# A change to a kernel

A Trainium2 kernel in raw Bass. Each change is traced through the code before it is run; then its result is given, and at the end why.

## The inputs

The reference program's inputs, by name, type and shape:

~~~text
x: float32 [3125, 256]
src: int32 [53125]
dst: int32 [53125]
L0_gnn_W: float32 [256, 256]
L0_gnn_b: float32 [256]
L0_gnn_alpha: float32 [1]
L0_mix_w_qkv: float32 [256, 768]
L0_mix_b_qkv: float32 [768]
L0_mix_kln_g: float32 [32]
L0_mix_kln_b: float32 [32]
L0_mix_vln_g: float32 [32]
L0_mix_vln_b: float32 [32]
L0_mix_w1: float32 [256, 256]
L0_mix_b1: float32 [256]
L0_mix_w2: float32 [256, 256]
L0_mix_b2: float32 [256]
L0_ffn_Wr: float32 [256, 8]
L0_ffn_br: float32 [8]
L0_ffn_W1: float32 [8, 256, 256]
L0_ffn_b1: float32 [8, 256]
L0_ffn_g1: float32 [8, 256]
L0_ffn_be1: float32 [8, 256]
L0_ffn_m1: float32 [8, 256]
L0_ffn_v1: float32 [8, 256]
L0_ffn_W2: float32 [8, 256, 256]
L0_ffn_b2: float32 [8, 256]
L0_ffn_g2: float32 [8, 256]
L0_ffn_be2: float32 [8, 256]
L0_ffn_m2: float32 [8, 256]
L0_ffn_v2: float32 [8, 256]
L0_ffn_Wo: float32 [8, 256, 256]
L0_ffn_bo: float32 [8, 256]
~~~

## The kernel

This version passes the check below. Parts that the changes do not touch are left out, as marked.

~~~python
import numpy as np
import concourse.bass as bass
from concourse import mybir
from contextlib import ExitStack
N, D, E = 3125, 256, 53125
P = 112
NT = 28
NP = P * NT
TG = 4
NG = NT // TG
GN = TG * P
LAST = N - (NT - 1) * P
EXP = 8
HC = 32
NH2 = 2 * D // HC
EP, EC, ECP = 125, 425, 432
CH = 24
# ... lines 18 to 26 stand in the diff
WS = WIN // 128
US = 8
SCALE = 2048.0
# ... lines 30 to 35 left out
def build(nc, x_d, edges_d, wffn_d, bn_d, wsm_d, col_d, row_d, bo_d, out_d):
    f32, f32r, f16, i32 = mybir.dt.float32, mybir.dt.float32r, mybir.dt.float16, mybir.dt.int32
    ACT = mybir.ActivationFunctionType
    ALU = mybir.AluOpType
    AX = mybir.AxisListType.X
    ds = bass.ds
    table_d = nc.dram_tensor("table_d", [NP, 2 * D], f16).ap()
    xc_d = nc.dram_tensor("xc_d", [NP, D], f32).ap()
    self_d = nc.dram_tensor("self_d", [NP, D], f32).ap()
    xnT_d = nc.dram_tensor("xnT_d", [NT, 128, 4 * P], f32).ap()
    cnt_d = nc.dram_tensor("cnt_d", [2, NP], f32).ap()
    ctx = ExitStack()
    with ctx:
        def sb(name, shape, dt, where=ctx):
            return where.enter_context(nc.sbuf_tensor(name, shape, dt))
# ... lines 51 to 53 left out
        win = sb("win", [128, NT, WS, 2], i32)
# ... lines 55 to 57 left out
        ident = sb("ident", [128, 128], f32)
        tbase = sb("tbase", [128, NT], f32)
# ... lines 60 to 63 left out
        bnsc = sb("bnsc", [128, 2, EXP, 2], f32)
        bnbi = sb("bnbi", [128, 2, EXP, 2], f32)
# ... lines 66 to 68 left out
        ro = sb("ro", [P, NT], f32)
# ... lines 70 to 78 stand in the diff
        ags = sb("ags", [P, TG, D], f32)
        pro = ExitStack()
        x_all = sb("x_all", [P, NT, D], f32, pro)
        edg = sb("edg", [EP, EC, 2], i32, pro)
# ... lines 83 to 85 left out
        xT = sb("xT", [128, XT, 2, 2, P], f32r, pro)
        sb("xT_rest", [128, 2 * (CA + CB) * CH - 2 * XT * 4 * P + 8], f16, pro)
        xn = sb("xn", [P, NT, D], f32, pro)
# ... lines 89 to 92 left out
        posn = sb("posn", [EP, EC], f32, pro)
        viol = sb("viol", [EP, EC], f32, pro)
        wsm = sb("wsm", [128, 2, SW], f32, pro)
        pro_small = dict(
            col=[128, 6], rowv=[128, RW], bn=[128, 2, 5, EXP, 2], bntmp=[128, 2, EXP, 2],
            nxt=[EP, 2], vs=[EP, 2], cnt_ab=[2 * CA, 2 * CB], cnt_t=[NT, 2, P], tot=[NT, 2], ltri=[NT, NT],
# ... lines 99 to 105 stand in the diff
        for k, s in pro_small.items():
            T[k] = sb("p_" + k, s, i32 if k == "nxt" else f32, pro)
# ... lines 108 to 111 left out
        def pair_buf(n):
            if n < TB_SLOTS:
# ... lines 114 to 119 stand in the diff
        fb_d = sb("fb_d", [EP, 1], f32, pro)
        fb_w = sb("fb_w", [EP, 3, NT], f32, pro)
# ... lines 122 to 152 left out
        h1 = sb("h1", [128, 2, 2, GN], f32r)
# ... lines 154 to 160 stand in the diff
        AGG = B[6]
        MP = B[7][:P, 0:D]
        MT = B[7][:, D:D + 2 * P]
        ML = B[7][:P, D + 2 * P:D + 2 * P + TG * EXP]
        S = {n: sem(n) for n in (
# ... lines 166 to 175 stand in the diff
            "g_ps g_act g_hi g_lo r_ps r_lg r_max r_sub r_exp r_sum w_ready xg_in bs_in0 bs_in1 row_added bs_used "
# ... lines 177 to 180 left out
        def after(eng, name, value):
            if not isinstance(value, int) or value > 0:
                eng.wait_ge(S[name], value + 1 if name in FROM_ONE else value)
        def settle(eng):
            eng.sem_inc(S["settled"], 1)
# ... lines 186 to 202 left out
        @block.sync
# ... lines 204 to 210 stand in the diff
            sp.dma_start(T["rowv"][:, :], row_d.to_broadcast([128, RW])).then_inc(S["row_in"], 16)
# ... lines 212 to 214 left out
            sp.wait_ge(S["consts"], 1)
# ... lines 216 to 221 stand in the diff
                             T["cnt_ab"][r:2 * CA:2, CB * r:CB * r + CB]).then_inc(S["cnt_out"], 16)
# ... lines 223 to 242 stand in the diff
                sp.dma_start(bs[:, k, 1, :], self_d[ds(t * P, P), :]).then_inc(S[f"bs_in{k}"], 16)
            def load_xg(q):
                settle(sp)
                sp.dma_start(xg[:, :, :, :, :].rearrange("p t h c n -> p t (h c n)").bitcast(f32),
                             xnT_d[ds(q * TG, TG), :, :].rearrange("t p n -> p t n")).then_inc(S["xg_in"], 16)
            sp.sem_inc(S["out_sent"], 1)
# ... lines 249 to 278 left out
        def _(pool):
            n = [0]
            def link(ins):
                n[0] += 1
                ins.then_inc(S["pool_link"], 1)
                pool.wait_ge(S["pool_link"], n[0])
# ... lines 285 to 311 left out
            pool.tensor_scalar(T["a1"][:, 2:3], T["rowv"][:P, R_A:R_A + 1], -1.0, -1.0, ALU.mult, ALU.add)
            link(pool.tensor_scalar(T["a1"][:, 1:2], T["rowv"][:P, R_A:R_A + 1], -1.0, 1.0, ALU.mult, ALU.add))
# ... lines 314 to 316 left out
            def gather_unit(t, u):
                for s in range(US):
                    pool.indirect_dma_start(
                        G[:, u, s, :], None, table_d,
# ... lines 321 to 327 stand in the diff
            for n_pair in range(NT // 2):
                pool.wait_ge(S["tb_ready"], n_pair + 1)
# ... lines 330 to 342 stand in the diff
                        .then_inc(S["fb_idx"], 1)
                    pool.wait_ge(S["fb_idx"], j + 1)
                    settle(pool)
                    pool.indirect_dma_start(fb_g[:, :], None, table_d,
                                            bass.IndirectOffsetOnAxis(ap=fb_e[:, 0:1], axis=0))\
                        .then_inc(S["fb_gath"], 16)
                pool.wait_ge(S["fb_scaled"], NT)
                pool.dma_start(self_d.rearrange("(t p) d -> p t d", p=P), x_all[:, :, :], accum_op=ALU.add)\
                    .then_inc(S["fb_add"], 16)
                pool.wait_ge(S["fb_add"], 16)
                pool.wait_ge(S["fb_neg"], 1)
                pool.dma_start(xc_d.rearrange("(t p) d -> p t d", p=P), x_all[:, :, :], accum_op=ALU.add)\
# ... lines 355 to 361 stand in the diff
            act.wait_ge(S["consts"], 2)
            for i in range(4):
                act.wait_ge(S["ln_var"], 7 * i + 7)
                act.activation(T["rstd"][:, 7 * i:7 * i + 7], T["mv"][:, 7 * i:7 * i + 7, 1], ACT.Sqrt,
                               bias=epsc[:P, :]).then_inc(S["ln_std"], 1)
                act.wait_ge(S["ln_ready"], i + 1)
                with act.Fori(7 * i, 7 * i + 7) as t:
                    act.activation(xn[:, ds(t, 1), :], x_all[:, ds(t, 1), :], ACT.Identity,
                                   bias=T["nmr"][:, ds(t, 1)], scale=T["rstd"][:, ds(t, 1)])\
# ... lines 371 to 384 left out
            act.wait_ge(S["dinv_sb"], 1)
# ... lines 386 to 388 left out
            act.activation(wkv[:, 0, :, :], wsm[:, :, O_KV:O_KV + 512], ACT.Copy).then_inc(S["wrest_hi"], 1)
# ... lines 390 to 446 stand in the diff
            act.sem_inc(S["pro_over"], 1)
            act.wait_ge(S["pro_over"], 3)
            act.wait_ge(S["fb_over"], 1)
            for k in range(XT):
                act.wait_ge(S[f"xT_out{k}"], 16 * (NT // XT))
# ... lines 452 to 482 left out
            def agg_high(q, t):
                after(act, "mp_ps", q * 8 + t if t else q * 8 - 4)
                act.wait_ge(S["mt_ps"], (mt_count(q, A_AT[t]) if t else a0_count(q)) + 1)
                act.activation(aT[:, 0, :, :], mt_of(q, t).rearrange("p (c n) -> p c n", c=2), ACT.Copy)\
                    .then_inc(S["mt_hi"], 1)
# ... lines 488 to 506 left out
            weights_high(0)
# ... lines 508 to 530 stand in the diff
                if prepare:
                    agg_high(q, 0)
# ... lines 533 to 575 left out
        def _(dve):
            n = [0]
            def link(ins):
                n[0] += 1
                ins.then_inc(S["dve_link"], 1)
                dve.wait_ge(S["dve_link"], n[0])
# ... lines 582 to 595 left out
            def one_hots(c, k):
                after(dve, "one_free", c - 1)
                for one, iota, m, i in ((oneA, iotaA, CA, 0), (oneB, iotaB, CB, 1)):
                    dve.tensor_tensor(one[:, k, :, :, :],
                                      iota[:, :, :].rearrange("p (o m) h -> p o m h", o=1)
# ... lines 601 to 607 stand in the diff
            dve.memset(ab_f[:, :, EC:ECP], -1.0)
            link(dve.tensor_copy(ab_f[:, :, 0:EC], ab_i[:, :, :]))
# ... lines 610 to 625 left out
            bnv = T["bn"]
            dve.tensor_scalar(T["bntmp"][:, :, :, :], bnv[:, :, 4, :, :], BN_EPS, None, ALU.add).then_inc(S["bn_v"], 1)
            with dve.Fori(2, NCH // 2 - 1) as i:
# ... lines 629 to 647 stand in the diff
                link(dve.reduce_sum(T["gm"][:, c, :], wv, axis=AX))
                link(dve.tensor_scalar(T["gm"][:, c, :], T["gm"][:, c, :], -1.0 / HC, None, ALU.mult))
                ins = dve.tensor_tensor(wv, wv, bc_in(T["gm"][:, c, :], HC), ALU.add)
# ... lines 651 to 663 left out
            link(dve.tensor_scalar(T["deg"][:, :], CNT[:P, 128:128 + NT], 1.0, None, ALU.add))
            dve.tensor_scalar(T["deg"][:, :], T["deg"][:, :], 1.0, None, ALU.max).then_inc(S["deg_sb"], 1)
# ... lines 666 to 677 left out
            def table_low(n):
                dve.wait_ge(S["xs_hi"], n + 1)
                buf = pair_buf(n)
                for m in range(2):
                    t = n * 2 + m
                    ins = dve.scalar_tensor_tensor(out=buf[:, m, 1, :], in0=xn[:, t, :], scalar=T["dS"][:, t:t + 1],
                                                   in1=buf[:, m, 0, :], op0=ALU.mult, op1=ALU.subtract)
# ... lines 685 to 690 stand in the diff
            dve.tensor_tensor(bkvs[32:33, :], T["bkv"][32:33, :], T["sq"][32:33, :], ALU.subtract)\
                .then_inc(S["wrest_lo"], 1)
# ... lines 693 to 735 stand in the diff
                    dve.wait_ge(S["dl_ready"], t + 1)
                after(dve, "unit_done", t * 2 + (half - 1))
                dve.tensor_tensor(oh[:, half, :, :], iota_rep[:, :, :], bc_out(dl[:, half * US:half * US + US], P),
                                  ALU.is_equal).then_inc(S["oh_ready"], 1)
            def agg_sum(t, dst):
                dve.wait_ge(S["alo_ready"], t + 1)
# ... lines 742 to 763 stand in the diff
                    .then_inc(S["wrest_lo"], 1)
            dve.wait_ge(S["kv_sum"], NT + 1)
# ... lines 766 to 777 left out
            for b in range(4):
                w = slice(32 * b, 32 * b + 32)
# ... lines 780 to 825 stand in the diff
                c = slice(128 * h, 128 * h + 128)
                dve.tensor_tensor(T["rT"][:, h, c], T["rT"][:, h, c], ident[:, :], ALU.add).then_inc(S["rT_sb"], 1)
# ... lines 828 to 854 left out
            def agg_own(q, t, src):
                if t == 0:
                    after(dve, "mt_ps", mt_count(q - 1, A_AT[3]) + 1)
                else:
                    dve.wait_ge(S["mt_ps"], (mt_count(q, A_AT[t - 1]) if t > 1 else a0_count(q)) + 1)
                dve.wait_ge(S[f"bs_in{t % 2}"], q * 64 + (t // 2 * 32 + 32))
                dve.wait_ge(S["agg_evac"], q * TG + (t + 2))
                dve.scalar_tensor_tensor(out=ag2[:, :], in0=bs[:, t % 2, 1, :], scalar=ro[:, ds(q * TG + t, 1)],
                                         in1=src, op0=ALU.mult, op1=ALU.add).then_inc(S["ag_ready"], 1)
                dve.tensor_tensor(bs[:, t % 2, 0, :], bs[:, t % 2, 0, :], brow[:, :], ALU.add)\
                    .then_inc(S["row_added"], 1)
            def agg_add(q, t):
                after(dve, "ag_ready", q * TG + t)
                agg_sum(q * TG + t, ag1[:, :])
                agg_own(q, t, ag1[:, :])
            def agg_cut(q, t):
                dve.wait_ge(S["mt_hi"], q * 8 + (t + 1))
                dve.tensor_tensor(aT[:, 1, :, :], mt_of(q, t).rearrange("p (c n) -> p c n", c=2),
                                  aT[:, 0, :, :].bitcast(f32), ALU.subtract).then_inc(S["mt_lo"], 1)
# ... lines 874 to 919 left out
            def add_expert(g, e):
                for t in range(TG):
# ... lines 922 to 930 left out
                    dve.scalar_tensor_tensor(out=acc[:, t, :], in0=YP[t], scalar=wn[:, t, e:e + 1],
                                             in1=xb[:, t, :] if e == 0 else acc[:, t, :],
                                             op0=ALU.mult, op1=ALU.add).then_inc(S["y_used"], 1)
            agg_own(0, 0, ags[:, 0, :])
            agg_cut(0, 0)
# ... lines 936 to 959 stand in the diff
# ... lines 960 to 1018 left out
        def _(pe):
# ... lines 1020 to 1040 left out
            pe.matmul(MSC[0:1, M_ST:M_ST + NT], T["tot"][:, 0:1], T["ltri"][:, :], start=True, stop=True)\
# ... lines 1042 to 1086 stand in the diff
                if half == 0:
                    pe.wait_ge(S["agg_evac"], t + 1)
                for s in range(US):
# ... lines 1090 to 1121 stand in the diff
                pe.matmul(TRP[h][:, 0:D], T["kvs"][:, h, :], wsm[:, h, O_WQ:O_WQ + D], start=True, stop=True)
# ... lines 1123 to 1250 left out
            def bias(g, t, last):
                small_bank(mt_count(g, W_AT - last) + 1, g * 8 + (4 + t))
# ... lines 1253 to 1269 stand in the diff
                    agg_transpose(q, 0)
# ... lines 1271 to 1342 left out
~~~

## The check

Each version is built for the chip and then run in the instruction-level simulator with its race detector on. The run must end, and the outputs must be finite and agree with the reference within bounds. A version can fail by a data race, a semaphore race, a deadlock, NaN or inf, wrong values, a read of memory that it has not written, or a refusal by the build. The simulator fills memory that was never written with NaN and refuses most reads of bytes that still belong to an earlier tile.

## Change 1, to the kernel above

~~~diff
--- before.py
+++ after.py
@@ -18,9 +18,11 @@
 NCH = ECP // CH
 CA, CB = NP // 64, 64
 WIN = 2048
-KV_PEEL, KV_BODY, KV_LOOP = 4, 8, 2
-KV_REST = KV_PEEL + KV_BODY * KV_LOOP
-UNIT_TURNS = (2, 6)
+UNIT_TURNS = {3: (0, 0), 7: (0, 1), 10: (1, 0), 14: (1, 1), 17: (2, 0), 20: (2, 1), 24: (3, 0)}
+HOT_TURNS = {1: (0, 0), 2: (0, 1), 5: (1, 0), 9: (1, 1), 12: (2, 0), 16: (2, 1), 19: (3, 0), 22: (3, 1)}
+EVAC_TURNS = {9: 0, 16: 1, 22: 2}
+CHECK_TURN = 16
+KVB = 3
 XT = 4
 TB_SLOTS = 7
 CONSTS = 16
@@ -70,9 +72,6 @@
         br_b = sb("br_b", [P, EXP], f32)
         epsc = sb("epsc", [128, 1], f32)
         flag = sb("flag", [1, 1], i32)
-        starts = sb("starts", [1, NT], i32)
-        stbc = sb("stbc", [128, NT], f32)
-        iotaP = sb("iotaP", [128, P], f32)
         alo = sb("alo", [P, D], f32)
         apl = sb("apl", [P, 1], f32)
         brow = sb("brow", [P, D], f32)
@@ -99,7 +98,7 @@
             ones=[128, 128], stf=[1, NT], deg=[P, NT], dinv=[P, NT], dS=[P, NT],
             bst=[P, 7, 6], mv=[P, NT, 2], rstd=[P, NT], nmr=[P, NT], a1=[P, 3],
             gm=[128, 2, NH2], gb=[33, NH2], bkv=[33, 512], one33=[33, P],
-            vsum=[P, D], sq=[P, 512], s2=[P, 2, NH2], kvn=[P, 2, 514], xc=[P, 2, D],
+            vsum=[P, D], sq=[P, 512], s2=[P, 2, 2, NH2], kvn=[P, KVB, 514],
             kvs=[128, 2, 128], kvt=[128, 2, 2, 128], rT=[128, 2, D], rb=[128, 2],
         )
         T = {}
@@ -114,6 +113,9 @@
                 return tb16[:, n, :, :, :]
             i = 2 * (n - TB_SLOTS)
             return G[:P, i // US, i % US:i % US + 2, :].rearrange("p m (h d) -> p m h d", h=2)
+        starts = sb("starts", [1, NT], i32, pro)
+        stbc = sb("stbc", [128, NT], f32, pro)
+        iotaP = sb("iotaP", [128, P], f32, pro)
         fb_e = sb("fb_e", [EP, 2], i32, pro)
         fb_g = sb("fb_g", [EP, 2 * D], f16, pro)
         fb_o = sb("fb_o", [EP, P], f16, pro)
@@ -154,7 +156,7 @@
         h2 = sb("h2", [128, 2, 2, GN], f32r)
         B = [ctx.enter_context(nc.psum_tensor(f"bank{i}", [128, 512], f32)) for i in range(8)]
         TRP = [B[0], B[1]]
-        KVP = [B[2], B[3]]
+        KVP = [B[2], B[3], B[5]]
         KA, KS, CNT, MSC = B[4], B[5], B[6], B[7]
         H1P, H2P = [B[0], B[1]], [B[2], B[3]]
         YP = [B[4][:P, 0:D], B[4][:P, D:2 * D], B[5][:P, 0:D], B[5][:P, D:2 * D]]
@@ -166,10 +168,10 @@
             "edges_in nxt_in x_in0 x_in1 x_in2 x_in3 wsm_in col_in row_in bn_in bo_in w_in0 w_in1 w_in2 w_in3 w_in4 w_in5 w_in6 w_in7 "
             "settled consts pool_link dve_link dve_loop_link "
             "ln_var ln_std ln_ready xn_ready one_ready one_free cnt_ps cnt_sb cnt_out cnt_in tot_sb cntT_ps "
-            "start_ps starts_sb stf_sb flag_ps flag_sb deg_sb deg_sqrt dinv_sb xc_out "
-            "xs_hi tb_ready tb_out own_out win_in "
+            "start_ps starts_sb stf_sb vs_ready flag_ps flag_sb deg_sb deg_sqrt dinv_sb xc_out "
+            "xs_hi tb_ready tb_out own_out win_in0 win_in1 win_in2 win_in3 "
             "wkv_ready wrest_hi wrest_lo w_hi w_lo bn_v bn_sd bn_ready rT_ps rT_sb wm_ps wm_hi wm_lo pro_over "
-            "xc_ready tr_ps xT_hi xT_lo xT_out0 xT_out1 xT_out2 xT_out3 kv_ps sq_ready s2_ready sd_ready kn_ready v_added kv_sum kvs_sb "
+            "tr_ps xT_hi xT_lo xT_out0 xT_out1 xT_out2 xT_out3 kv_ps sq_ready s2_ready sd_ready kn_ready v_added kv_sum kvs_sb "
             "fb_zero fb_link fb_wt fb_idx fb_gath fb_oh fb_mm fb_sum fb_res fb_scaled fb_add fb_neg fb_over "
             "gath0 gath1 dl_ready unit_done oh_ready agg_evac alo_ready ag_ready "
             "mt_ps mt_hi mt_lo mp_ps mp_free st_ready var_ready std_ready rs_ready nmr_ready xn2_ready "
@@ -204,7 +206,8 @@
         def _(sp):
             e3 = edges_d.rearrange("(p j) two -> p j two", p=EP)
             xv = x_d.rearrange("(t p) d -> p t d", p=P)
-            sp.dma_start(edg[:, :, :], e3).then_inc(S["edges_in"], 16)
+            for r in (slice(0, 120), slice(120, EP)):
+                sp.dma_start(edg[r, :, :], e3[r, :, :]).then_inc(S["edges_in"], 16)
             for i in range(4):
                 sp.dma_start(x_all[:, 7 * i:7 * i + 7, :], xv[:, 7 * i:7 * i + 7, :]).then_inc(S[f"x_in{i}"], 16)
             sp.dma_start(T["nxt"][0:EP - 1, :], e3[1:EP, 0, :]).then_inc(S["nxt_in"], 16)
@@ -216,6 +219,13 @@
             for t in range(TG):
                 sp.dma_start(bo4[EXP * t:EXP * t + EXP, t, :], bo_d).then_inc(S["bo_in"], 16)
             sp.dma_start(wst[:, :, :, :], wffn_d[:, 0, :, :, :]).then_inc(S["w_in0"], 16)
+            for i in range(4):
+                sp.wait_ge(S["xn_ready"], 7 * i + 7)
+                sp.dma_start(self_d.rearrange("(t p) d -> p t d", p=P)[:, 7 * i:7 * i + 7, :],
+                             xn[:, 7 * i:7 * i + 7, :]).then_inc(S["own_out"], 16)
+                if i == 0:
+                    sp.dma_start(xc_d.rearrange("(a b) d -> a (b d)", a=64),
+                                 x_d.rearrange("(a b) d -> a (b d)", a=64)).then_inc(S["xc_out"], 16)
             sp.wait_ge(S["cnt_sb"], 1)
             for r in range(2):
                 sp.dma_start(cnt_d[r, :].rearrange("(a b) -> a b", b=CB),
@@ -223,20 +233,20 @@
             sp.wait_ge(S["cnt_out"], 32)
             sp.dma_start(T["cnt_t"][:, :, :], cnt_d.rearrange("r (t p) -> t r p", p=P)).then_inc(S["cnt_in"], 16)
             ef = edges_d.rearrange("e two -> (e two)")
+            def load_window(t):
+                after(sp, f"win_in{t % 4}", t // 4 * 16)
+                v = sp.value_load(starts[0:1, t:t + 1], min_val=0, max_val=E - WIN)
+                sp.dma_start(win[:, t, :, :].rearrange("p s two -> p (s two)"),
+                             ef[ds(v * 2, 2 * WIN)].rearrange("(p k) -> p k", p=128)).then_inc(S[f"win_in{t % 4}"], 16)
             sp.wait_ge(S["starts_sb"], 1)
-            with sp.Fori(0, NT) as t:
-                v = sp.value_load(starts[0:1, ds(t, 1)], min_val=0, max_val=E - WIN)
-                sp.dma_start(win[:, ds(t, 1), :, :].rearrange("p o s two -> p o (s two)"),
-                             ef[ds(v * 2, 2 * WIN)].rearrange("(p o k) -> p o k", p=128, o=1))\
-                    .then_inc(S["win_in"], 16)
-                sp.wait_ge(S["win_in"], (t + 1) * 16)
-                settle(sp)
-            for i in range(4):
-                sp.wait_ge(S["xn_ready"], 7 * i + 7)
-                sp.dma_start(self_d.rearrange("(t p) d -> p t d", p=P)[:, 7 * i:7 * i + 7, :],
-                             xn[:, 7 * i:7 * i + 7, :]).then_inc(S["own_out"], 16)
-            sp.dma_start(xc_d.rearrange("(a b) d -> a (b d)", a=64), x_d.rearrange("(a b) d -> a (b d)", a=64))\
-                .then_inc(S["xc_out"], 16)
+            for t in range(4):
+                load_window(t)
+            for t in range(NT):
+                sp.wait_ge(S["xT_lo"], t + 1)
+                sp.dma_start(xnT_d[t, :, :], xT[:, t % XT, :, :, :].rearrange("p h c n -> p (h c n)").bitcast(f32))\
+                    .then_inc(S[f"xT_out{t % XT}"], 16)
+                if t + 4 < NT:
+                    load_window(t + 4)
             def load_base(t, k):
                 settle(sp)
                 sp.dma_start(bs[:, k, 0, :], xc_d[ds(t * P, P), :]).then_inc(S[f"bs_in{k}"], 16)
@@ -321,7 +331,7 @@
                         bass.IndirectOffsetOnAxis(ap=win[:, t, u * US + s, 0:1], axis=0),
                     ).then_inc(S[f"gath{u}"], 16)
             def tile_gathers(t):
-                pool.wait_ge(S["win_in"], (t + 1) * 16)
+                pool.wait_ge(S[f"win_in{t % 4}"], (t // 4 + 1) * 16)
                 for u in range(2):
                     after(pool, "unit_done", t * 2 - 1 + u)
                     gather_unit(t, u)
@@ -330,13 +340,13 @@
                 pool.dma_start(table_d[n_pair * (2 * P):(n_pair + 1) * (2 * P), :].rearrange("(m p) d -> p m d", p=P),
                                pair_buf(n_pair).rearrange("p m h d -> p m (h d)")).then_inc(S["tb_out"], 16)
             pool.wait_ge(S["tb_out"], 16 * (NT // 2))
-            for t in range(TG):
+            for t in range(2):
                 tile_gathers(t)
-            pool.wait_ge(S["own_out"], 16 * 4)
-            pool.wait_ge(S["xc_out"], 16)
             pool.wait_ge(S["flag_sb"], 1)
             needed = pool.value_load(flag[0:1, 0:1], min_val=0, max_val=1)
             with pool.If(needed > 0):
+                pool.wait_ge(S["own_out"], 16 * 4)
+                pool.wait_ge(S["xc_out"], 16)
                 with pool.Fori(0, EC) as j:
                     pool.wait_ge(S["fb_mm"], j * NT + 1)
                     pool.tensor_copy(fb_e[:, :], edg[:, ds(j, 1), :].rearrange("p o two -> p (o two)"))\
@@ -355,7 +365,7 @@
                     .then_inc(S["fb_add"], 16)
                 pool.wait_ge(S["fb_add"], 32)
             pool.sem_inc(S["fb_over"], 1)
-            for t in range(TG, NT):
+            for t in range(2, NT):
                 tile_gathers(t)
         @block.scalar
         def _(act):
@@ -390,57 +400,37 @@
             act.activation(T["sq"][0:33, :].bitcast(f32r), T["bkv"][:, :], ACT.Copy).then_inc(S["wrest_hi"], 1)
             act.activation(bkvs[0:32, :], T["bkv"][0:32, :], ACT.Copy).then_inc(S["wrest_hi"], 1)
             act.activation(onesr[:, :], T["one33"][:, :], ACT.Copy).then_inc(S["wrest_hi"], 1)
-            def kv_copy(t, k):
-                after(act, "tr_ps", t - 1)
-                act.activation(T["xc"][:, k % 2:k % 2 + 1, :], xn[:, ds(t, 1), :], ACT.Copy).then_inc(S["xc_ready"], 1)
-            def kv_high(t, k, i):
+            def kv_high(t):
                 act.wait_ge(S["tr_ps"], t + 1)
                 after(act, "kv_ps", t - (XT - 1))
-                after(act, f"xT_out{k}", i * 16)
-                act.activation(xT[:, k, 0, :, :], TRP[k % 2][:, 0:2 * P].rearrange("p (c n) -> p c n", c=2), ACT.Copy)\
+                after(act, f"xT_out{t % XT}", t // XT * 16)
+                act.activation(xT[:, t % XT, 0, :, :], TRP[t % 2][:, 0:2 * P].rearrange("p (c n) -> p c n", c=2), ACT.Copy)\
                     .then_inc(S["xT_hi"], 1)
-            def kv_square(t, k):
+            def kv_square(t):
                 act.wait_ge(S["kv_ps"], t + 1)
                 after(act, "s2_ready", t)
-                act.activation(T["sq"][:, :], KVP[k % 2][:P, :], ACT.Square).then_inc(S["sq_ready"], 1)
-                act.wait_ge(S["xT_lo"], t + 1)
-                act.dma_start(xnT_d[ds(t, 1), :, :].rearrange("o p n -> p o n"),
-                              xT[:, k, :, :, :].rearrange("p (o h) c n -> p o (h c n)", o=1).bitcast(f32))\
-                    .then_inc(S[f"xT_out{k}"], 16)
+                act.activation(T["sq"][:, :], KVP[t % KVB][:P, :], ACT.Square).then_inc(S["sq_ready"], 1)
             def kv_deviation(t):
                 act.wait_ge(S["s2_ready"], t + 1)
-                after(act, "kn_ready", t)
-                act.activation(T["s2"][:, 1, :], T["s2"][:, 0, :], ACT.Sqrt, bias=epsc[:P, :], scale=1.0 / HC)\
-                    .then_inc(S["sd_ready"], 1)
-            def kv_turn(t, k, i):
-                const = isinstance(t, int)
-                if not const or 2 <= t < NT + 2:
-                    kv_deviation(t - 2)
-                if not const or t + 1 < NT:
-                    kv_copy(t + 1, (k + 1) % XT)
-                if not const or t < NT:
-                    kv_high(t, k, i)
-                if not const or 1 <= t < NT + 1:
-                    kv_square(t - 1, (k - 1) % XT)
+                after(act, "kn_ready", t - 1)
+                act.activation(T["s2"][:, t % 2, 1, :], T["s2"][:, t % 2, 0, :], ACT.Sqrt, bias=epsc[:P, :],
+                               scale=1.0 / HC).then_inc(S["sd_ready"], 1)
             def agg_low(t):
                 act.wait_ge(S["unit_done"], t * 2 + 2)
                 act.wait_ge(S["agg_evac"], t + 1)
                 act.activation(alo[:, :], AGG[:P, D:2 * D], ACT.Copy, scale=rd[:, ds(t, 1)])\
                     .then_inc(S["alo_ready"], 1)
-            kv_copy(0, 0)
-            for t in range(KV_PEEL):
-                kv_turn(t, t % XT, t // XT)
-            with act.Fori(0, KV_LOOP) as j:
-                for m in range(KV_BODY):
-                    kv_turn(j * KV_BODY + (KV_PEEL + m), (KV_PEEL + m) % XT, j * (KV_BODY // XT) + (KV_PEEL + m) // XT)
-                agg_low(j)
-            for t in range(KV_REST, NT + 2):
-                kv_turn(t, t % XT, t // XT)
-                if t == KV_REST + KV_BODY - 1:
-                    agg_low(KV_LOOP)
+            for t in range(NT + 2):
+                if t < NT:
+                    kv_high(t)
+                if t >= 2:
+                    kv_deviation(t - 2)
+                if t in EVAC_TURNS:
+                    agg_low(EVAC_TURNS[t])
+                if 1 <= t <= NT:
+                    kv_square(t - 1)
             for w, o, m in ((wgT, O_WT, D), (w2s, O_W2, D), (wrs, O_WR, EXP)):
                 act.activation(w[:, 0, :, :], wsm[:, :, o:o + m], ACT.Copy).then_inc(S["wrest_hi"], 1)
-            agg_low(KV_LOOP + 1)
             act.wait_ge(S["wm_ps"], 1)
             for c in range(2):
                 act.activation(wms[:, 0, c, :], KVP[c][:, 0:D], ACT.Copy).then_inc(S["wm_hi"], 1)
@@ -508,23 +498,25 @@
             agg_high(0, 0)
             mlp(0)
             for t in range(TG):
-                if t < TG - 1:
+                if t < 2:
                     agg_high(0, t + 1)
                 deviation(0, t)
                 norm(0, t)
+                if t == 2:
+                    agg_low(TG - 1)
+                    agg_high(0, 3)
                 load_weights(t + 3)
                 for e in ((), (1,), (2,), (3, 4))[t]:
                     weights_high(e)
             load_weights(7)
             for t in range(TG):
                 x2_high(0, t)
-                if t == 0:
-                    agg_low(TG)
             weights_high(5)
             weights_high(6)
             expert_relu(0, 0, 0)
             expert_high(0, 0, 0)
             softmax(0)
+            agg_low(TG)
             weights_high(7)
             def group(g, prepare, ahead):
                 q = g + 1
@@ -601,7 +593,7 @@
                                       .to_broadcast([EP, CH // 2, m, 2]),
                                       ab_f[:, i, ds(c * CH, CH)].rearrange("p (j o h) -> p j o h", o=1, h=2)
                                       .to_broadcast([EP, CH // 2, m, 2]), ALU.is_equal).then_inc(S["one_ready"], 1)
-            dve.wait_ge(S["edges_in"], 16)
+            dve.wait_ge(S["edges_in"], 32)
             dst = edg[:, :, 1]
             dve.tensor_scalar(ab_i[:, 0, :], dst, 6, None, ALU.logical_shift_right)
             link(dve.tensor_scalar(ab_i[:, 1, :], dst, 63, None, ALU.bitwise_and))
@@ -629,19 +621,6 @@
                 one_hots(i * 2 + 1, 1)
                 one_hots(i * 2 + 2, 0)
             one_hots(NCH - 1, 1)
-            dve.wait_ge(S["nxt_in"], 16)
-            link(dve.memset(viol[:, :], 0.0))
-            dve.tensor_tensor(viol[:, 0:EC - 1], edg[:, 0:EC - 1, 1], edg[:, 1:EC, 1], ALU.is_gt)
-            link(dve.tensor_tensor(viol[0:EP - 1, EC - 1:EC], edg[0:EP - 1, EC - 1, 1:2], T["nxt"][0:EP - 1, 1:2],
-                                   ALU.is_gt))
-            link(dve.reduce_sum(T["vs"][:, 0:1], viol[:, :], axis=AX))
-            dve.wait_ge(S["bn_sd"], 1)
-            link(dve.reciprocal(T["bntmp"][:, :, :, :], T["bntmp"][:, :, :, :]))
-            link(dve.tensor_tensor(bnsc[:, :, :, :], T["bntmp"][:, :, :, :], bnv[:, :, 1, :, :], ALU.mult))
-            link(dve.tensor_tensor(T["bntmp"][:, :, :, :], bnv[:, :, 0, :, :], bnv[:, :, 3, :, :], ALU.subtract))
-            link(dve.tensor_tensor(T["bntmp"][:, :, :, :], T["bntmp"][:, :, :, :], bnsc[:, :, :, :], ALU.mult))
-            dve.tensor_tensor(bnbi[:, :, :, :], T["bntmp"][:, :, :, :], bnv[:, :, 2, :, :], ALU.add)\
-                .then_inc(S["bn_ready"], 1)
             dve.wait_ge(S["wsm_in"], 16)
             for c in range(2):
                 wv = wsm[:, c, O_KV:O_KV + 512].rearrange("p (h d) -> p h d", d=HC)
@@ -685,6 +664,12 @@
                 ins.then_inc(S["tb_ready"], 1)
             for pair in range(NT // 2):
                 table_low(pair)
+            dve.wait_ge(S["nxt_in"], 16)
+            link(dve.memset(viol[:, :], 0.0))
+            dve.tensor_tensor(viol[:, 0:EC - 1], edg[:, 0:EC - 1, 1], edg[:, 1:EC, 1], ALU.is_gt)
+            link(dve.tensor_tensor(viol[0:EP - 1, EC - 1:EC], edg[0:EP - 1, EC - 1, 1:2], T["nxt"][0:EP - 1, 1:2],
+                                   ALU.is_gt))
+            dve.reduce_sum(T["vs"][:, 0:1], viol[:, :], axis=AX).then_inc(S["vs_ready"], 1)
             dve.wait_ge(S["wrest_hi"], 4)
             dve.tensor_tensor(wkv[:, 1, :, :], wsm[:, :, O_KV:O_KV + 512], wkv[:, 0, :, :].bitcast(f32), ALU.subtract)\
                 .then_inc(S["wrest_lo"], 1)
@@ -693,43 +678,37 @@
             dve.wait_ge(S["flag_ps"], 1)
             dve.tensor_copy(stbc[:, :], MSC[:, M_BC:M_BC + NT])
             dve.tensor_scalar(flag[:, :], MSC[0:1, M_FL:M_FL + 1], 0.5, None, ALU.is_gt).then_inc(S["flag_sb"], 1)
-            def kv_low(t, k):
+            def kv_low(t):
+                k = t % XT
                 dve.wait_ge(S["xT_hi"], t + 1)
                 dve.tensor_tensor(xT[:, k, 1, :, :], TRP[k % 2][:, 0:2 * P].rearrange("p (c n) -> p c n", c=2),
                                   xT[:, k, 0, :, :].bitcast(f32), ALU.subtract).then_inc(S["xT_lo"], 1)
             def kv_squares(t):
                 dve.wait_ge(S["sq_ready"], t + 1)
-                dve.reduce_sum(T["s2"][:, 0, :], T["sq"][:, :].rearrange("p (h d) -> p h d", d=HC), axis=AX)\
+                after(dve, "sd_ready", t - 1)
+                dve.reduce_sum(T["s2"][:, t % 2, 0, :], T["sq"][:, :].rearrange("p (h d) -> p h d", d=HC), axis=AX)\
                     .then_inc(S["s2_ready"], 1)
-            def kv_norm(t, k):
+            def kv_norm(t):
                 dve.wait_ge(S["sd_ready"], t + 1)
-                dve.reciprocal(T["s2"][:, 1, :], T["s2"][:, 1, :]).then_inc(S["dve_loop_link"], 1)
-                after(dve, "kv_sum", t - 1)
-                after(dve, "v_added", t - 1)
+                dve.reciprocal(T["s2"][:, t % 2, 1, :], T["s2"][:, t % 2, 1, :]).then_inc(S["dve_loop_link"], 1)
+                after(dve, "kv_sum", t - (KVB - 1))
+                after(dve, "v_added", t - (KVB - 1))
                 dve.wait_ge(S["dve_loop_link"], t + 1)
-                dve.tensor_tensor(T["kvn"][:, k % 2, :].rearrange("p (a m) -> p a m", a=2)[:, :, 0:D]
+                dve.tensor_tensor(T["kvn"][:, t % KVB, :].rearrange("p (a m) -> p a m", a=2)[:, :, 0:D]
                                   .rearrange("p a (h d) -> p a h d", d=HC),
-                                  KVP[k % 2][:P, :].rearrange("p (a h d) -> p a h d", a=2, d=HC),
-                                  T["s2"][:, 1, :].rearrange("p (a h o) -> p a h o", a=2, o=1)
+                                  KVP[t % KVB][:P, :].rearrange("p (a h d) -> p a h d", a=2, d=HC),
+                                  T["s2"][:, t % 2, 1, :].rearrange("p (a h o) -> p a h o", a=2, o=1)
                                   .to_broadcast([P, 2, NH2 // 2, HC]), ALU.mult).then_inc(S["kn_ready"], 1)
-            def v_add(t, k, rows=P):
+            def v_add(t):
+                rows = LAST if t == NT - 1 else P
                 dve.wait_ge(S["kn_ready"], t + 1)
                 after(dve, "v_added", t)
-                dve.tensor_tensor(T["vsum"][:rows, :], T["vsum"][:rows, :], T["kvn"][:rows, k % 2, D + 1:2 * D + 1], ALU.add)\
-                    .then_inc(S["v_added"], 1)
-            def kv_turn(t, k):
-                const = isinstance(t, int)
-                if not const or 2 <= t < NT + 2:
-                    kv_norm(t - 2, k)
-                if not const or t < NT:
-                    kv_low(t, k)
-                if not const or 1 <= t < NT + 1:
-                    kv_squares(t - 1)
-                if not const or 2 <= t < NT + 2:
-                    v_add(t - 2, k, LAST if const and t - 2 == NT - 1 else P)
+                dve.tensor_tensor(T["vsum"][:rows, :], T["vsum"][:rows, :], T["kvn"][:rows, t % KVB, D + 1:2 * D + 1],
+                                  ALU.add).then_inc(S["v_added"], 1)
             def one_hot(t, half):
                 if half == 0:
-                    dve.wait_ge(S["win_in"], t * 16 + 16)
+                    if isinstance(t, int):
+                        dve.wait_ge(S[f"win_in{t % 4}"], (t // 4 + 1) * 16)
                     after(dve, "oh_ready", t * 2)
                     dve.tensor_scalar(dl[:, :], win[:, ds(t, 1), :, 1].rearrange("p o s -> p (o s)"),
                                       tbase[:, ds(t, 1)], None, ALU.subtract).then_inc(S["dl_ready"], 1)
@@ -742,22 +721,60 @@
                 dve.scalar_tensor_tensor(out=dst, in0=AGG[:P, 0:D], scalar=rd[:, ds(t, 1)], in1=alo[:, :],
                                          op0=ALU.mult, op1=ALU.add).then_inc(S["agg_evac"], 1)
             dve.sem_inc(S["agg_evac"], 1)
-            one_hot(0, 0)
-            one_hot(0, 1)
-            for t in range(KV_PEEL):
-                kv_turn(t, t % XT)
-            with dve.Fori(0, KV_LOOP) as j:
-                for m in range(KV_BODY):
-                    kv_turn(j * KV_BODY + (KV_PEEL + m), (KV_PEEL + m) % XT)
-                    if m in UNIT_TURNS:
-                        one_hot(j + 1, UNIT_TURNS.index(m))
-                agg_sum(j, ags[:, ds(j, 1), :].rearrange("p o d -> p (o d)"))
-            for t in range(KV_REST, NT + 2):
-                kv_turn(t, t % XT)
-                if t - KV_REST in UNIT_TURNS:
-                    one_hot(KV_LOOP + 1, UNIT_TURNS.index(t - KV_REST))
-                if t == KV_REST + KV_BODY - 1:
-                    agg_sum(KV_LOOP, ags[:, KV_LOOP, :])
+            def check_flag():
+                dve.wait_ge(S["flag_sb"], 1)
+                needed = dve.value_load(flag[0:1, 0:1], min_val=0, max_val=1)
+                with dve.If(needed > 0):
+                    dve.wait_ge(S["xn_ready"], NT)
+                    dve.memset(x_all[:, :, :], 0.0).then_inc(S["fb_zero"], 1)
+                    dve.wait_ge(S["fb_zero"], 1)
+                    with dve.Fori(0, EC) as j:
+                        off, ins_, wt = fb_w[:, 0, :], fb_w[:, 1, :], fb_w[:, 2, :]
+                        dve.tensor_copy(fb_d[:, :], edg[:, ds(j, 1), 1]).then_inc(S["fb_link"], 1)
+                        dve.tensor_scalar(wt, stbc[:EP, :], posn[:, ds(j, 1)], 0.0, ALU.subtract, ALU.is_le)
+                        dve.tensor_scalar(ins_, stbc[:EP, :], posn[:, ds(j, 1)], float(-WIN), ALU.subtract, ALU.is_gt)\
+                            .then_inc(S["fb_link"], 1)
+                        dve.wait_ge(S["fb_link"], j * 3 + 2)
+                        dve.tensor_scalar(off, tbase[:EP, :], fb_d[:, 0:1], -1.0, ALU.subtract, ALU.mult)
+                        dve.tensor_tensor(ins_, ins_, wt, ALU.mult).then_inc(S["fb_link"], 1)
+                        dve.wait_ge(S["fb_link"], j * 3 + 3)
+                        dve.tensor_scalar(wt, ins_, -1.0, 1.0, ALU.mult, ALU.add).then_inc(S["fb_wt"], 1)
+                        dve.wait_ge(S["fb_wt"], j + 1)
+                        settle(dve)
+                        with dve.Fori(0, NT) as t:
+                            q = j * NT + t
+                            dve.tensor_scalar(fb_o[:, :], iotaP[:EP, :], fb_w[:, 0, ds(t, 1)], fb_w[:, 2, ds(t, 1)],
+                                              ALU.is_equal, ALU.mult).then_inc(S["fb_oh"], 1)
+                            for half in range(2):
+                                if half == 0:
+                                    dve.wait_ge(S["fb_mm"], q + 2)
+                                else:
+                                    dve.wait_ge(S["fb_sum"], q + 1)
+                                xs = x_all[:, ds(t, 1), :].rearrange("p o d -> p (o d)")
+                                dve.tensor_tensor(xs, xs, CNT[:P, half * D:half * D + D], ALU.add)\
+                                    .then_inc(S["fb_sum" if half == 0 else "fb_res"], 1)
+                            dve.wait_ge(S["fb_res"], q + 1)
+                    with dve.Fori(0, NT) as t:
+                        dve.tensor_scalar(x_all[:, ds(t, 1), :], x_all[:, ds(t, 1), :], T["deg"][:, ds(t, 1)], 1.0 / SCALE,
+                                          ALU.mult, ALU.mult).then_inc(S["fb_scaled"], 1)
+                    dve.wait_ge(S["fb_add"], 16)
+                    dve.tensor_scalar(x_all[:, :, :], x_all[:, :, :], T["a1"][:, 2:3], None, ALU.mult)\
+                        .then_inc(S["fb_neg"], 1)
+            for t in range(NT + 3):
+                if 2 <= t < NT + 2:
+                    kv_squares(t - 2)
+                if t < NT:
+                    kv_low(t)
+                if t >= 3:
+                    v_add(t - 3)
+                if t in HOT_TURNS:
+                    one_hot(*HOT_TURNS[t])
+                if t in EVAC_TURNS:
+                    agg_sum(EVAC_TURNS[t], ags[:, EVAC_TURNS[t], :])
+                if 2 <= t < NT + 2:
+                    kv_norm(t - 2)
+                if t == CHECK_TURN:
+                    check_flag()
             dve.wait_ge(S["wrest_hi"], 7)
             for w, o, m in ((wgT, O_WT, D), (w2s, O_W2, D), (wrs, O_WR, EXP)):
                 dve.tensor_tensor(w[:, 1, :, :], wsm[:, :, o:o + m], w[:, 0, :, :].bitcast(f32), ALU.subtract)\
@@ -780,46 +797,13 @@
                 ins = dve.tensor_tensor(T["kvs"][w, :, w], T["kvt"][w, 0, :, w], T["kvt"][w, 1, :, w], ALU.add)
             ins.then_inc(S["kvs_sb"], 1)
             one_hot(TG, 0)
-            one_hot(TG, 1)
-            agg_sum(KV_LOOP + 1, ags[:, KV_LOOP + 1, :])
-            dve.wait_ge(S["flag_sb"], 1)
-            needed = dve.value_load(flag[0:1, 0:1], min_val=0, max_val=1)
-            with dve.If(needed > 0):
-                dve.wait_ge(S["xn_ready"], NT)
-                dve.memset(x_all[:, :, :], 0.0).then_inc(S["fb_zero"], 1)
-                dve.wait_ge(S["fb_zero"], 1)
-                with dve.Fori(0, EC) as j:
-                    off, ins_, wt = fb_w[:, 0, :], fb_w[:, 1, :], fb_w[:, 2, :]
-                    dve.tensor_copy(fb_d[:, :], edg[:, ds(j, 1), 1]).then_inc(S["fb_link"], 1)
-                    dve.tensor_scalar(wt, stbc[:EP, :], posn[:, ds(j, 1)], 0.0, ALU.subtract, ALU.is_le)
-                    dve.tensor_scalar(ins_, stbc[:EP, :], posn[:, ds(j, 1)], float(-WIN), ALU.subtract, ALU.is_gt)\
-                        .then_inc(S["fb_link"], 1)
-                    dve.wait_ge(S["fb_link"], j * 3 + 2)
-                    dve.tensor_scalar(off, tbase[:EP, :], fb_d[:, 0:1], -1.0, ALU.subtract, ALU.mult)
-                    dve.tensor_tensor(ins_, ins_, wt, ALU.mult).then_inc(S["fb_link"], 1)
-                    dve.wait_ge(S["fb_link"], j * 3 + 3)
-                    dve.tensor_scalar(wt, ins_, -1.0, 1.0, ALU.mult, ALU.add).then_inc(S["fb_wt"], 1)
-                    dve.wait_ge(S["fb_wt"], j + 1)
-                    settle(dve)
-                    with dve.Fori(0, NT) as t:
-                        q = j * NT + t
-                        dve.tensor_scalar(fb_o[:, :], iotaP[:EP, :], fb_w[:, 0, ds(t, 1)], fb_w[:, 2, ds(t, 1)],
-                                          ALU.is_equal, ALU.mult).then_inc(S["fb_oh"], 1)
-                        for half in range(2):
-                            if half == 0:
-                                dve.wait_ge(S["fb_mm"], q + 2)
-                            else:
-                                dve.wait_ge(S["fb_sum"], q + 1)
-                            xs = x_all[:, ds(t, 1), :].rearrange("p o d -> p (o d)")
-                            dve.tensor_tensor(xs, xs, CNT[:P, half * D:half * D + D], ALU.add)\
-                                .then_inc(S["fb_sum" if half == 0 else "fb_res"], 1)
-                        dve.wait_ge(S["fb_res"], q + 1)
-                with dve.Fori(0, NT) as t:
-                    dve.tensor_scalar(x_all[:, ds(t, 1), :], x_all[:, ds(t, 1), :], T["deg"][:, ds(t, 1)], 1.0 / SCALE,
-                                      ALU.mult, ALU.mult).then_inc(S["fb_scaled"], 1)
-                dve.wait_ge(S["fb_add"], 16)
-                dve.tensor_scalar(x_all[:, :, :], x_all[:, :, :], T["a1"][:, 2:3], None, ALU.mult)\
-                    .then_inc(S["fb_neg"], 1)
+            dve.wait_ge(S["bn_sd"], 1)
+            link(dve.reciprocal(T["bntmp"][:, :, :, :], T["bntmp"][:, :, :, :]))
+            link(dve.tensor_tensor(bnsc[:, :, :, :], T["bntmp"][:, :, :, :], bnv[:, :, 1, :, :], ALU.mult))
+            link(dve.tensor_tensor(T["bntmp"][:, :, :, :], bnv[:, :, 0, :, :], bnv[:, :, 3, :, :], ALU.subtract))
+            link(dve.tensor_tensor(T["bntmp"][:, :, :, :], T["bntmp"][:, :, :, :], bnsc[:, :, :, :], ALU.mult))
+            dve.tensor_tensor(bnbi[:, :, :, :], T["bntmp"][:, :, :, :], bnv[:, :, 2, :, :], ALU.add)\
+                .then_inc(S["bn_ready"], 1)
             dve.wait_ge(S["rT_ps"], 1)
             for h in range(2):
                 link(dve.tensor_copy(T["rT"][:, h, :], TRP[h][:, 0:D]))
@@ -936,24 +920,30 @@
             weights_low(0)
             mlp(0)
             for t in range(TG):
-                if t < TG - 1:
+                if t < 2:
                     agg_own(0, t + 1, ags[:, t + 1, :])
                 residual(0, t)
-                if t < TG - 1:
+                if t < 2:
                     agg_cut(0, t + 1)
                 scales(0, t)
+                if t == 2:
+                    agg_sum(TG - 1, ags[:, TG - 1, :])
+                    agg_own(0, 3, ags[:, 3, :])
+                    agg_cut(0, 3)
+                    one_hot(TG, 1)
                 for e in ((), (), (1,), (2, 3))[t]:
                     weights_low(e)
             for t in range(TG):
                 x2_cut(0, t)
-                if t == 0:
-                    agg_add(1, 0)
-                    one_hot(TG + 1, 0)
             weights_low(4)
             weights_low(5)
             cut_low("l1", 0, 0)
             softmax(0)
             router_weights(0)
+            for k in range(4):
+                dve.wait_ge(S[f"win_in{k}"], NT // 4 * 16)
+            agg_add(1, 0)
+            one_hot(TG + 1, 0)
             weights_low(6)
             weights_low(7)
             def group(g, prepare, ahead):
@@ -1042,45 +1032,38 @@
                 .then_inc(S["start_ps"], 1)
             pe.wait_ge(S["stf_sb"], 1)
             pe.matmul(MSC[:, M_BC:M_BC + NT], ones[0:1, :], T["stf"][:, :], start=True, stop=True)
+            pe.wait_ge(S["vs_ready"], 1)
             pe.matmul(MSC[0:1, M_FL:M_FL + 1], T["vs"][:, 0:1], ones[:EP, 0:1], start=True, stop=False)
             pe.matmul(MSC[0:1, M_FL:M_FL + 1], T["tot"][:, 1:2], ones[:NT, 0:1], start=False, stop=True)\
                 .then_inc(S["flag_ps"], 1)
             pe.matmul(KA[:, :], fb_z[:, 0:128], fb_z[:, :], start=True, stop=False, skip_group_check=True)
             pe.wait_ge(S["wrest_lo"], 2)
-            def kv_transpose(t, k):
-                pe.wait_ge(S["xc_ready"], t + 1)
+            def kv_transpose(t):
+                pe.wait_ge(S["xn_ready"], t + 1)
                 after(pe, "xT_lo", t - 1)
                 for c in range(2):
-                    ins = pe.transpose(TRP[k % 2][:, c * P:c * P + P], T["xc"][:, k % 2, 128 * c:128 * c + 128],
-                                       ident[:P, :P])
+                    ins = pe.transpose(TRP[t % 2][:, c * P:c * P + P], xn[:, t, 128 * c:128 * c + 128], ident[:P, :P])
                 ins.then_inc(S["tr_ps"], 1)
-            def kv_project(t, k):
+            def kv_project(t):
+                k = t % XT
                 pe.wait_ge(S["xT_lo"], t + 1)
-                after(pe, "kn_ready", t - 1)
-                out = KVP[k % 2][:P, :]
+                after(pe, "kn_ready", t - (KVB - 1))
+                out = KVP[t % KVB][:P, :]
                 pe.matmul(out, onesr[:, :], bkvs[:, :], start=True, stop=False)
                 for c in range(2):
                     pe.matmul(out, xT[:, k, 0, c, :], wkv[:, 0, c, :], start=False, stop=False)
                     pe.matmul(out, xT[:, k, 0, c, :], wkv[:, 1, c, :], start=False, stop=False)
                     ins = pe.matmul(out, xT[:, k, 1, c, :], wkv[:, 0, c, :], start=False, stop=c == 1)
                 ins.then_inc(S["kv_ps"], 1)
-            def kv_sum(t, k, rows=P, last=False):
+            def kv_sum(t):
                 pe.wait_ge(S["kn_ready"], t + 1)
-                kvn = T["kvn"]
+                kvn, k, last = T["kvn"], t % KVB, t == NT - 1
+                rows = LAST if last else P
                 for h in range(2):
-                    ins = pe.matmul(KA[:, 129 * h:129 * h + 129], kvn[:rows, k % 2, 128 * h:128 * h + 128],
-                                    kvn[:rows, k % 2, D + 129 * h:D + 129 * h + 129], start=False, stop=last,
+                    ins = pe.matmul(KA[:, 129 * h:129 * h + 129], kvn[:rows, k, 128 * h:128 * h + 128],
+                                    kvn[:rows, k, D + 129 * h:D + 129 * h + 129], start=False, stop=last,
                                     skip_group_check=True)
                 ins.then_inc(S["kv_sum"], 1)
-            def kv_turn(t, k):
-                const = isinstance(t, int)
-                if not const or t < NT:
-                    kv_transpose(t, k)
-                if not const or 1 <= t <= NT:
-                    kv_project(t - 1, (k - 1) % XT)
-                if not const or t >= 3:
-                    last = const and t - 3 == NT - 1
-                    kv_sum(t - 3, (k - 3) % XT, LAST if last else P, last)
             def agg(t, half):
                 pe.wait_ge(S[f"gath{half}"], (t + 1) * (US * 16))
                 pe.wait_ge(S["oh_ready"], t * 2 + (half + 1))
@@ -1090,32 +1073,32 @@
                     ins = pe.matmul(AGG[:P, :], oh[:, half, :, s], G[:, half, s, :],
                                     start=half == 0 and s == 0, stop=half == 1 and s == US - 1)
                 ins.then_inc(S["unit_done"], 1)
-            for t in range(KV_PEEL):
-                kv_turn(t, t % XT)
-            with pe.Fori(0, KV_LOOP) as j:
-                for m in range(KV_BODY):
-                    kv_turn(j * KV_BODY + (KV_PEEL + m), (KV_PEEL + m) % XT)
-                    if m in UNIT_TURNS:
-                        agg(j, UNIT_TURNS.index(m))
-            for t in range(KV_REST, NT + 3):
-                kv_turn(t, t % XT)
-                if t - KV_REST in UNIT_TURNS:
-                    agg(KV_LOOP, UNIT_TURNS.index(t - KV_REST))
+            def check_flag():
+                pe.wait_ge(S["flag_sb"], 1)
+                needed = pe.value_load(flag[0:1, 0:1], min_val=0, max_val=1)
+                with pe.If(needed > 0):
+                    pe.wait_ge(S["agg_evac"], 3)
+                    pe.sem_inc(S["fb_mm"], 1)
+                    with pe.Fori(0, EC) as j:
+                        pe.wait_ge(S["fb_gath"], (j + 1) * 16)
+                        settle(pe)
+                        with pe.Fori(0, NT) as t:
+                            pe.wait_ge(S["fb_oh"], j * NT + (t + 1))
+                            pe.matmul(CNT[:P, :], fb_o[:, :], fb_g[:, :], start=True, stop=True).then_inc(S["fb_mm"], 1)
+            kv_transpose(0)
+            for t in range(NT + 3):
+                if 1 <= t <= NT:
+                    kv_project(t - 1)
+                if t + 1 < NT:
+                    kv_transpose(t + 1)
+                if t >= 3:
+                    kv_sum(t - 3)
+                if t in UNIT_TURNS:
+                    agg(*UNIT_TURNS[t])
+                if t == CHECK_TURN:
+                    check_flag()
             pe.wait_ge(S["v_added"], NT)
             pe.matmul(KS[:, 0:D], ones[:P, :], T["vsum"][:, :], start=True, stop=True).then_inc(S["kv_sum"], 1)
-            agg(KV_LOOP + 1, 0)
-            agg(KV_LOOP + 1, 1)
-            pe.wait_ge(S["flag_sb"], 1)
-            needed = pe.value_load(flag[0:1, 0:1], min_val=0, max_val=1)
-            with pe.If(needed > 0):
-                pe.wait_ge(S["agg_evac"], TG + 1)
-                pe.sem_inc(S["fb_mm"], 1)
-                with pe.Fori(0, EC) as j:
-                    pe.wait_ge(S["fb_gath"], (j + 1) * 16)
-                    settle(pe)
-                    with pe.Fori(0, NT) as t:
-                        pe.wait_ge(S["fb_oh"], j * NT + (t + 1))
-                        pe.matmul(CNT[:P, :], fb_o[:, :], fb_g[:, :], start=True, stop=True).then_inc(S["fb_mm"], 1)
             pe.wait_ge(S["kvs_sb"], 1)
             pe.wait_ge(S["col_in"], 16)
             for h in range(2):
@@ -1253,17 +1236,19 @@
                 pe.matmul(MP, wT[:, :], bo4[:, t, :], start=True, stop=True).then_inc(S["mp_ps"], 1)
             agg_transpose(0, 0)
             mlp(0)
-            agg(TG, 0)
             for t in range(TG):
                 project(0, t)
+                if t == 1:
+                    agg(TG - 1, 1)
                 if t < TG - 1:
                     agg_transpose(0, t + 1)
-                if t == 0:
-                    agg(TG, 1)
             for t in range(TG):
                 x2_transpose(0, t)
+                if t == 0:
+                    agg(TG, 0)
             layer1(0, 0)
             route(0)
+            agg(TG, 1)
             def group(g, prepare, ahead):
                 q, last = g + 1, int(not prepare)
                 if prepare:
~~~

### Trace

1. Hunks in order.
- Constants: the `KV_*` names go; `UNIT_TURNS`, `HOT_TURNS`, `EVAC_TURNS`, `CHECK_TURN=16` and `KVB=3` arrive.
- `starts`, `stbc`, `iotaP` move from `ctx` to `pro`; `xc` goes; `kvn` gets 3 slots and `s2` 2.
- `KVP` gains B[5], which is also `KS`.
- Semaphores: `win_in0..3` and `vs_ready` come; `win_in` and `xc_ready` go.
- SP: edges in two DMAs; `own_out` and `xc_out` stores earlier; windows on four semaphores; `xnT_d` stores moved from ACT.
- Pool: two gathered tiles before the flag; waits on `own_out` and `xc_out` go inside the `If`.
- ACT, DVE, PE: KV loop unrolled; the fallback moves to turn 16; the end of tile 3 and tile 4 of the aggregation go later.
- DVE: `viol` and the bn block move.

2. Space. `xc` frees 2*256*4 = 2048 bytes; `kvn` adds 514*4 = 2056; `s2` adds 128. The moved tensors take 112+112+448 = 672 from one scope to the other. By these sizes the prologue peak grows by about 136 bytes. The total cannot be formed, and the growth is small.

3. Edges. Both DMAs add 16 to `edges_in`; DVE now waits for 32, the full count of both. The Trainium skill says only the full increment means that data has landed; 32 can be met only by both. Closed.

4. Windows. Load t waits `after(sp, f"win_in{t % 4}", t // 4 * 16)`: t=0 no wait, t=4 waits 16, t=27 waits 96. One load per semaphore is in flight. Pool and DVE wait `(t // 4 + 1) * 16`: 16 for t=0, 32 for t=4, 112 for t=27. Dynamic DVE calls have no wait, but `NT // 4 * 16` = 112 on all four precedes `group`. Closed.

5. KV slots. `kv_project(t)` overwrites the bank of t-3 after `kn_ready` >= t-2, which `kv_norm(t-3)` gives. `kv_norm(t)` overwrites `kvn` slot t%3 after `kv_sum` and `v_added` reach t-2, so both reads of t-3 are done. For t=3 the count is 1; for t=27 it is 25. `s2[t%2,1]` is rewritten after `kn_ready` t-1, and `s2[t%2,0]` after `sd_ready` t-1, each covering t-2. `KS` in B[5] waits `v_added` 28, which follows `kn_ready` 28. `kvn` columns 256 and 513 are not written by `kv_norm`; their initialization is left out.

6. xT. ACT rewrites slot t%4 after `xT_out` >= 16*(t//4); SP stores after `xT_lo` t+1. At t=4 that is 16, at t=27 it is 96. Transposes read `xn` after `xn_ready` t+1 and reuse TRP after `xT_lo` t-1. Closed.

7. Is there a turn cycle? At DVE turn 2, `kv_squares(0)` needs ACT `kv_square(0)` from turn 1, which needs PE project 0 from turn 1. `kv_norm(0)` needs ACT deviation 0, behind `kv_high(2)`, whose transpose PE issues in turn 1. At turn 29, only squares and norm 27 and the trailing v_add remain. Each demand points to the same turn's earlier line or a previous turn. No cycle.

8. Aggregation. PE units: 0,0 at 3; 0,1 at 7; 1,0 at 10; 1,1 at 14; 2,0 at 17; 2,1 at 20; 3,0 at 24. DVE `one_hot(1,0)` at 5 needs `unit_done` 1; `one_hot(3,1)` at 22 needs 6, from turn 20. Sums 0, 1, 2 at 9, 16, 22 raise `agg_evac` from 1 to 2, 3, 4; `agg(3,0)` needs 4. PE then does `agg(3,1)` at project turn 1. ACT and DVE consume it at t=2, making 5, which `agg_own(0,3)` and `agg(4,0)` wait for. `one_hot(4,1)` needs `unit_done` 8, already met by `agg(3,1)`. `agg(4,1)` needs `oh_ready` 10 and is issued before `agg_low(4)` is needed. Closed.

9. Fallback. At turn 16 `agg_evac` is 3, matching PE's `pe.wait_ge(S["agg_evac"], 3)`. B[6] is next written by `agg(2,0)`, which waits on tile 2's gather; Pool issues that after `fb_scaled`, past the last `fb_res`. Before the flag, Pool needs only `unit_done` 1 and 2 for tile 1. `vs` is written before `vs_ready`, on which PE waits. The moved bn chain links its own dependent operations. Closed.

10. `starts` is now overlaid after the prologue. SP's last read of it, `load_window(27)`, precedes its stores of tiles 24 to 27, and ACT waits `xT_out` 112 on all four. Closed.

11. Removed waits. Before, Pool did `pool.wait_ge(S["own_out"], 16 * 4)` and `pool.wait_ge(S["xc_out"], 16)` on every run, then `pool.sem_inc(S["fb_over"], 1)`. So `fb_over` meant the stores into `self_d` and `xc_d` had landed and the store's reads of `xn` were over. Now both waits stand under `pool.If(needed > 0)`. With flag 0, `fb_over` rises after two tiles of gathers, with no wait of Pool's on `own_out` or `xc_out` before it.

12. Who else completes them? SP issues the stores, then later `load_base` reads `xc_d[ds(t * P, P), :]` and `self_d[ds(t * P, P), :]`. Does the shared SP queue order them? No: the Trainium skill states that a DMA which reads what an earlier DMA wrote must wait on its completion semaphore; the same queue or engine does not order them. SP's `xn_ready` waits concern only the source. `cnt_out`, `win_in` and `xT_out` belong to other DMAs and cannot stand for `own_out`.

13. A second victim is `xn` itself, a `pro` tensor read by the `self_d` stores. ACT's printed gate before the main phase is `pro_over` 3, `fb_over` 1 and every `xT_out`. The ACT list names the DMA that `fb_over` did not cover and omits `own_out`, which it did cover. No printed wait on `own_out` or `xc_out` remains for flag 0. SP's lines 249 to 278 are left out, so a wait there cannot be excluded, but the diff adds none.

14. Weighing. Counts, slots and turn order close. The open place is the pair of waits that moved into the conditional: `load_base` reads of `self_d` and `xc_d`, and reuse of `xn`, against stores whose completion nothing printed awaits. A race detector can report that even if the stores finish long before in time. The unseen `kvn` initialization ranks below it. The forecast is a data race, tempered by the left-out SP lines.

Verdict before the run: it fails with a data race (chance of passing: 36 in 100).

### Result

The version passed the check. It also gave the right result on a Trainium2 chip.

## Why change 1 passed

A near version read memory that it had not written, or went out of bounds:

~~~text
RuntimeError: Attempt to read data for sbuf tensor p_vs (id: 49) accessed memory that's uninitialized
~~~

From that version to this one:

~~~diff
--- before.py
+++ after.py
@@ -169,5 +169,5 @@
             "settled consts pool_link dve_link dve_loop_link "
             "ln_var ln_std ln_ready xn_ready one_ready one_free cnt_ps cnt_sb cnt_out cnt_in tot_sb cntT_ps "
-            "start_ps starts_sb stf_sb flag_ps flag_sb deg_sb deg_sqrt dinv_sb xc_out "
+            "start_ps starts_sb stf_sb vs_ready flag_ps flag_sb deg_sb deg_sqrt dinv_sb xc_out "
             "xs_hi tb_ready tb_out own_out win_in0 win_in1 win_in2 win_in3 "
             "wkv_ready wrest_hi wrest_lo w_hi w_lo bn_v bn_sd bn_ready rT_ps rT_sb wm_ps wm_hi wm_lo pro_over "
@@ -670,5 +670,5 @@
             link(dve.tensor_tensor(viol[0:EP - 1, EC - 1:EC], edg[0:EP - 1, EC - 1, 1:2], T["nxt"][0:EP - 1, 1:2],
                                    ALU.is_gt))
-            link(dve.reduce_sum(T["vs"][:, 0:1], viol[:, :], axis=AX))
+            dve.reduce_sum(T["vs"][:, 0:1], viol[:, :], axis=AX).then_inc(S["vs_ready"], 1)
             dve.wait_ge(S["wrest_hi"], 4)
             dve.tensor_tensor(wkv[:, 1, :, :], wsm[:, :, O_KV:O_KV + 512], wkv[:, 0, :, :].bitcast(f32), ALU.subtract)\
@@ -1033,4 +1033,5 @@
             pe.wait_ge(S["stf_sb"], 1)
             pe.matmul(MSC[:, M_BC:M_BC + NT], ones[0:1, :], T["stf"][:, :], start=True, stop=True)
+            pe.wait_ge(S["vs_ready"], 1)
             pe.matmul(MSC[0:1, M_FL:M_FL + 1], T["vs"][:, 0:1], ones[:EP, 0:1], start=True, stop=False)
             pe.matmul(MSC[0:1, M_FL:M_FL + 1], T["tot"][:, 1:2], ones[:NT, 0:1], start=False, stop=True)\
~~~

The place that could most easily have broken is `T["vs"]`. Change 1 moves the `viol` block from before the `wsm` work to after `table_low`. Its reader stays put: PE's `pe.matmul(MSC[0:1, M_FL:M_FL + 1], T["vs"][:, 0:1], ...)`, behind `pe.wait_ge(S["stf_sb"], 1)`. In the kernel before the change, `link` made DVE wait for `reduce_sum` before going on. `stf_sb`, whose producer is left out, likely rose later and so covered `vs`; after the move it no longer does.

The near version kept `link(dve.reduce_sum(T["vs"][:, 0:1], ...))`, which orders only DVE, and PE had no wait for it. Its message names `p_vs`, the tensor `sb("p_" + k, ...)` makes, as uninitialized. The only printed reader is that matmul, and the only wait that the repair adds stands right before it. This version puts `.then_inc(S["vs_ready"], 1)` on the reduction itself and `pe.wait_ge(S["vs_ready"], 1)` before the matmul. The rule comes from the Trainium skill: engines run in parallel and only semaphores order them. The message shows the uninitialized read.

The other reuses hold by printed counts: `after(pe, "kn_ready", t - (KVB - 1))` for `KVP`, and the `kv_sum` and `v_added` waits for `kvn`. The chip run also gave the right result.

The trace in hindsight. Steps 12 and 14 went wrong; in step 13 the printed facts hold, but the pass does not bear out its "second victim". Step 12 says of `cnt_out`, `win_in` and `xT_out` that they "cannot stand for `own_out`", without counting DMA engines. The Trainium skill says a semaphore increment lands only after every earlier write from that SDMA engine, across its queues. By its rule for k, the 112-partition `self_d` stores, the 64-row `xc_d` copy and the 128-partition `xnT_d` stores each use 16. SP issues the `xnT_d` stores last, and ACT waits `act.wait_ge(S[f"xT_out{k}"], 16 * (NT // XT))`. On the chip those increments therefore bear on the earlier stores too. Whether the race detector credits this is not run separately, and the wait before `load_base` is not printed.

Step 14 then turned a missing printed wait into a race forecast; the pass shows no such fault was reported. Step 9 closed `vs` with the right line but did not see it as the riskiest move. The counts in steps 3 to 8 hold on recount.

To carry over. When a producer block moves later on its engine, check every other engine that reads its result: a wait that covered the read by program order may no longer do so, and a same-engine link does not replace it.
